# A change to a kernel

A Trainium2 kernel in Tile. Each change is traced through the code before it is run; then its result is given, and at the end why.

## The kernel

This version passes the check below. Lines that stand in the diff are not repeated here, as marked.

~~~python
from collections import deque
from contextlib import ExitStack
import concourse.bass as bass
import concourse.tile as tile
from concourse import mybir
# ... lines 6 to 11 stand in the diff
AX = mybir.AxisListType
PSUM = bass.MemoryType.PSUM
P = 128
TS = 16
# ... lines 16 to 22 stand in the diff
    tc: tile.TileContext,
    x: bass.AP,
    h0: bass.AP,
    w_ih: bass.AP,
    w_hh: bass.AP,
    b_ih: bass.AP,
    b_hh: bass.AP,
    w_gate: bass.AP,
    w_gate_up: bass.AP,
    w_down: bass.AP,
    w_sh_gate_up: bass.AP,
    w_sh_down: bass.AP,
    out: bass.AP,
):
    nc = tc.nc
    B, T, D = x.shape
    G3 = w_ih.shape[1]
    E = w_gate.shape[1]
    IM = w_down.shape[1]
    ISH = w_sh_down.shape[0]
    NQ = D // P
    NB = T // TS
# ... lines 45 to 68 stand in the diff
    ps_t = ctx.enter_context(tc.tile_pool(name="ps_t", bufs=2, space=PSUM))
    ps_o = ctx.enter_context(tc.tile_pool(name="ps_o", bufs=1, space=PSUM))
    ctx.enter_context(tc.manual_schedule())
    x_tiles = {}
    def load_x(k, queue=nc.sync):
        xt = xpool.tile([P, D], F32, tag="x", name=f"x_{k}")
# ... lines 75 to 81 stand in the diff
            w_ih[:, g * D : (g + 1) * D].rearrange("(q p) n -> p q n", p=P),
# ... lines 83 to 96 stand in the diff
    wg = wts.tile([P, NQ, E], F32, name="wg")
    wsu = [wts.tile([P, NQ, 2, IM], F32, name=f"wsu_{c}") for c in range(NSH)]
    wsd = [wts.tile([P, NF, D], F32, name=f"wsd_{c}") for c in range(NSH)]
    def load_shared():
        nc.sync.dma_start(wg, w_gate.rearrange("(q p) e -> p q e", p=P))
        up = w_sh_gate_up.rearrange("(q p) (two c f) -> p q two c f", p=P, two=2, f=IM)
        down = w_sh_down.rearrange("(c f p) n -> c p f n", p=P, f=NF)
        for c in range(NSH):
# ... lines 105 to 110 stand in the diff
    seeds_n = const.tile([P, SC, P], F32, name="seeds_n")
    seed_hn = const.tile([P, P], F32, name="seed_hn")
# ... lines 113 to 121 stand in the diff
    nc.gpsimd.memset(before, 0.0)
    nc.gpsimd.memset(upto, 0.0)
    for e in range(E):
# ... lines 125 to 147 stand in the diff
            dram.tile([4, B, TS, P], F32, name=f"gid_n_{i}"),
            dram.tile([4, B, TS, 2 * P], F32, name=f"gid_rz_{i}"),
        ]
        for i in range(2)
    ]
    nc.vector.tensor_tensor(
        bias[:, 0 : 2 * D], bias[:, 0 : 2 * D], bias_h, ALU.add
    )
    b_hn = b_hh[2 * D : G3].rearrange("(q j i) -> j q i", q=NQ, j=4)
    for j in range(4):
        nc.gpsimd.dma_start(
# ... lines 159 to 173 stand in the diff
        n = ps.shape[-1]
        nc.tensor.matmul(ps, seeds[0][:, 0, 0:P], seeds[0][:, 0, 0:n], start=True, stop=True)
    xT_of = {}
    def transpose_x(k):
        ps = ps_t.tile([P, NQ, P], F32, tag="tp", name=f"xTp_{k}")
        for q in range(NQ):
            nc.tensor.transpose(ps[:, q, :], x_tiles[k][:, q * P : (q + 1) * P], ident)
        xT = two.tile([P, NQ, P], F32, tag="xT", name=f"xT_{k}", bufs=1)
        nc.scalar.copy(xT, ps)
        xT_of[k] = xT
    def project(k, g):
        box = {}
        def piece(q):
            if q == 0:
                box["ps"] = ps_mm.tile([P, D], F32, tag="mm", name=f"gip_{k}_{g}")
            ps = box["ps"]
            nc.tensor.matmul(
                ps,
                xT_of[k][:, q, :],
                wih[:, q, g * D : (g + 1) * D],
                start=(q == 0),
                stop=(q == NQ - 1),
            )
            if q < NQ - 1:
                return
            nc.vector.tensor_tensor(
                gi[:, :, g, :].rearrange("p j (q i) -> p j q i", i=32),
                ps.rearrange("p (q j i) -> p j q i", j=4, i=32),
                bias[:, g * D : (g + 1) * D].rearrange("p (q j i) -> p j q i", j=4, i=32),
                ALU.add,
            )
            if g > 0:
                to = gi_dram[k % 2][g % 2].rearrange("j b t n -> (b t) j n")
                if g == 1:
                    nc.sync.dma_start(to.rearrange("p j (a n) -> p j a n", a=2), gi[:, :, 0:2, :])
                else:
                    nc.sync.dma_start(to, gi[:, :, 2, :])
                    projected.add(k)
        return [(MM, lambda q=q: piece(q)) for q in range(NQ)]
    projected = set()
    def load_seeds(c):
        k, o = divmod(c * SC, TS)
        assert k in projected
        steps = slice(o, o + SC)
        for tile_, src in zip((seeds_n, seeds[c % NS]), gi_dram[k % 2]):
            for j in range(4):
                nc.sync.dma_start(tile_[32 * j : 32 * j + B], src[j, :, steps, :])
    def turn_seeds(c):
        nT_of[c] = two.tile([P, SC, NQ, 32], F32, tag="nT", name=f"nT_{c}", bufs=1)
        nc.vector.transpose(
            nT_of[c].rearrange("p t q b -> p (t q b)"), seeds_n.rearrange("p t a -> p (t a)")
        )
    nT_of = {}
    def open_gates(n, part):
        c, t = divmod(n, SC)
        if part == 0:
            nc.scalar.copy(ps_rz, seeds[c % NS][:, t, 0 : 2 * P])
        else:
            nc.scalar.copy(ps_n, seed_hn)
    whh_v = whh.rearrange("p q (a j i) -> p q a j i", j=4, i=32)
    hc_of = {}
    def step(n):
        k, t = divmod(n, TS)
        c, ts = divmod(n, SC)
        hT, new = states[n % NH], states[(n + 1) % NH][:, :, 0:B]
        for ps, lo, hi in ((ps_rz, 0, 2 * NQ), (ps_n, 2 * NQ, 3 * NQ)):
            for q in range(NQ):
                for j in range(4):
                    nc.tensor.matmul(
                        ps[32 * j : 32 * j + B, :].rearrange("p (a i) -> p a i", i=32),
                        hT[:, q, 0:B],
                        whh_v[:, q, lo:hi, j, :],
                        start=False,
                        stop=(q == NQ - 1),
                        skip_group_check=True,
                    )
        gT = state.tile([P, 2 * NQ, 32], F32, tag="gT", name=f"gT_{n}")
        nc.vector.transpose(gT.rearrange("p a b -> p (a b)"), ps_rz)
        rz = state.tile([P, 2 * NQ, B], F32, tag="rz", name=f"rz_{n}")
        nc.scalar.activation(rz, gT[:, :, 0:B], AF.Sigmoid)
        if n + 1 < T:
            open_gates(n + 1, 0)
        gn = state.tile([P, NQ, 32], F32, tag="gn", name=f"gn_{n}")
        nc.vector.transpose(gn.rearrange("p a b -> p (a b)"), ps_n)
        nt = state.tile([P, NQ, B], F32, tag="nt", name=f"nt_{n}")
        nc.vector.tensor_tensor(nt, gn[:, :, 0:B], rz[:, 0:NQ, :], ALU.mult)
        nc.vector.tensor_tensor(nt, nT_of[c][:, ts, :, 0:B], nt, ALU.add)
        nn = state.tile([P, NQ, B], F32, tag="nn", name=f"nn_{n}")
        nc.scalar.activation(nn, nt, AF.Tanh)
        if n + 1 < T:
            open_gates(n + 1, 1)
        omz = state.tile([P, NQ, B], F32, tag="omz", name=f"omz_{n}")
        nc.vector.tensor_scalar(omz, rz[:, NQ:, :], -1.0, 1.0, ALU.mult, ALU.add)
        zh = state.tile([P, NQ, B], F32, tag="zh", name=f"zh_{n}")
        nc.vector.tensor_tensor(zh, rz[:, NQ:, :], hT[:, :, 0:B], ALU.mult)
        nc.vector.tensor_tensor(nn, omz, nn, ALU.mult)
        nc.vector.tensor_tensor(new, nn, zh, ALU.add)
        if t == 0:
            hc_of[k] = two.tile([P, NQ, P], F32, tag="hc", name=f"hc_{k}")
        nc.gpsimd.tensor_copy(
# ... lines 274 to 281 stand in the diff
        for q in range(NQ):
            nc.tensor.matmul(ps, hc[:, q, :], wg[:, q, :], start=(q == 0), stop=(q == NQ - 1))
        lg = two.tile([P, E], F32, tag="lg", name=f"lg_{k}")
        nc.scalar.copy(lg, ps)
        lg_of[k] = lg
    def order_experts(k):
        lg = lg_of[k]
        of_j = lg.unsqueeze(1).broadcast_to([P, E, E])
        of_e = lg.unsqueeze(2).broadcast_to([P, E, E])
        gt = two.tile([P, E, E], F32, tag="gt", name=f"gt_{k}", bufs=1)
        eq = two.tile([P, E, E], F32, tag="eq", name=f"eq_{k}", bufs=1)
        nc.vector.tensor_tensor(gt, of_j, of_e, ALU.is_gt)
        nc.vector.tensor_tensor(eq, of_j, of_e, ALU.is_equal)
        nc.vector.tensor_tensor(eq, eq, before, ALU.mult)
        nc.vector.tensor_tensor(gt, gt, eq, ALU.add)
        rank = two.tile([P, E], F32, tag="rank", name=f"rank_{k}")
        nc.vector.tensor_reduce(rank, gt, AX.X, ALU.add)
        rank_of[k] = rank
    def weigh(k):
        lg, rank = lg_of.pop(k), rank_of.pop(k)
# ... lines 302 to 309 stand in the diff
        nc.vector.tensor_tensor(gap8, ch[:, 0, :], ch[:, 1, :], ALU.subtract)
# ... lines 311 to 363 stand in the diff
        for q in range(NQ):
# ... lines 365 to 449 stand in the diff
            for f in range(NF):
                nc.tensor.transpose(ps[:, f, :], box["act"][:, f * P : (f + 1) * P], ident)
            actT = two.tile([P, NF, P], F32, tag="actT", name=f"actT_{name}")
            nc.scalar.copy(actT, ps)
            box["actT"] = actT
        def down(f):
            done(f, box["actT"][:, f, :], w_down_(f))
        return (
            [(NQ * TR, before_)] if before_ else [],
            [(MM, lambda q=q: up(q)) for q in range(NQ)],
            [(NF * TR, turn)],
            [(MM, lambda f=f: down(f)) for f in range(NF)],
        )
    def into_block(k, order, n):
        def done(f, lhs, rhs):
            if order == 0 and f == 0:
                po_of[k] = ps_o.tile([P, D], F32, tag="po", name=f"po_{k}")
            last = order == n - 1 and f == NF - 1
            nc.tensor.matmul(po_of[k], lhs, rhs, start=(order == 0 and f == 0), stop=last)
# ... lines 469 to 483 stand in the diff
            {},
# ... lines 485 to 600 stand in the diff
        last, oldest = under_way["up"], under_way["turn"]
        ups = last[1] if last else []
        queue.extend(stages[0] if stages else [])
        queue.extend(ups[: NQ // 2])
        queue.extend(oldest[2] if oldest else [])
# ... lines 606 to 618 stand in the diff
            work()
    nc.vector.transpose(states[0].rearrange("p q b -> p (q b)"), h.rearrange("p q i -> p (q i)"))
    for c in range(NS):
        load_seeds(c)
        if c == 0:
            turn_seeds(0)
# ... lines 625 to 631 stand in the diff
            at.setdefault(t, []).append((cost, work))
# ... lines 633 to 674 stand in the diff
            step(n)
            if (n + 1) % SC == 0 and n + 1 < T:
                turn_seeds((n + 1) // SC)
                if (n + 1) // SC + NS - 1 < T // SC:
# ... lines 679 to 686 stand in the diff
            later_on = sum(cost for s, pieces in at.items() if s >= t for cost, _ in pieces)
# ... lines 688 to 714 stand in the diff
]
_OUTS = [((8, 256, 512), "float32")]
def kernel(**inputs):
    import numpy as _np
    import concourse.bacc as _bacc
    import concourse.tile as _tile
    from concourse import mybir as _mybir
    from concourse.bass_utils import run_bass_kernel_spmd as _run
    nc = _bacc.Bacc("TRN2", target_bir_lowering=False, num_devices=1)
    arrays, args = {}, []
    for name in _INS:
        a = _np.ascontiguousarray(inputs[name])
        arrays[f"in_{name}_dram"] = a
        args.append(nc.dram_tensor(f"in_{name}_dram", a.shape, _mybir.dt.from_np(a.dtype), kind="ExternalInput").ap())
    for i, (shape, dtype) in enumerate(_OUTS):
        dt = _mybir.dt.from_np(_np.dtype(dtype))
        args.append(nc.dram_tensor(f"out_{i}_dram", shape, dt, kind="ExternalOutput").ap())
    with _tile.TileContext(nc) as tc:
        kernel_body(tc, *args)
    r = _run(nc, [arrays], core_ids=[0])
    return r.results[0]["out_0_dram"]
~~~

## The check

Each version is built for the chip and then run in the instruction-level simulator with its race detector on. The run must end, and the outputs must be finite and agree with the reference within bounds. A version can fail by a data race, a semaphore race, a deadlock, NaN or inf, wrong values, a read of memory that it has not written, or a refusal by the build. The simulator fills memory that was never written with NaN and refuses most reads of bytes that still belong to an earlier tile. Tile gives a tile its slot at its first write; tiles of one tag take their slots in the order in which the code first writes them, while other ready work may be reordered; a deadlock over slots is found when the kernel is built.

## Change 1, to the kernel above

~~~diff
--- before.py
+++ after.py
@@ -6,6 +6,7 @@
 from concourse.masks import make_identity, make_upper_triangular
 from concourse._compat import with_exitstack
 F32 = mybir.dt.float32
+BF16 = mybir.dt.bfloat16
 I32 = mybir.dt.int32
 AF = mybir.ActivationFunctionType
 ALU = mybir.AluOpType
@@ -16,7 +17,6 @@
 SC = 4
 NS = 2
 NH = 4
-WINDOWS = (8, 7)
 @with_exitstack
 def kernel_body(
     ctx: ExitStack,
@@ -45,24 +45,17 @@
     NSH = ISH // IM
     NF = IM // P
     assert B * TS == P and D == 512 and G3 == 3 * D and IM == 256 and ISH % IM == 0
-    ends = [sum(WINDOWS[: w + 1]) for w in range(len(WINDOWS))]
-    assert ends[-1] < NB
-    WT = max(WINDOWS) * P
-    NT = (2 * WT - E) // P + E
-    NM = WT // P
-    n_tiles = [(2 * w * P - E) // P + E for w in WINDOWS]
-    def window_of(k):
-        return next((w for w, e in enumerate(ends) if k < e), None)
+    NTOK = B * T
+    NT = (2 * NTOK - E) // P + E
+    NM = NTOK // P
+    NW = NQ + NF
+    assert NT <= P and E * NW == 2 * 2 * 3 * NQ
     const = ctx.enter_context(tc.tile_pool(name="const", bufs=1))
     wts = ctx.enter_context(tc.tile_pool(name="wts", bufs=1))
-    up_pool = ctx.enter_context(tc.tile_pool(name="up", bufs=3))
-    down_pool = ctx.enter_context(tc.tile_pool(name="down", bufs=4))
-    xpool = ctx.enter_context(tc.tile_pool(name="xpool", bufs=4))
-    one = ctx.enter_context(tc.tile_pool(name="one", bufs=1))
+    xpool = ctx.enter_context(tc.tile_pool(name="xpool", bufs=3))
     state = ctx.enter_context(tc.tile_pool(name="state", bufs=1))
     two = ctx.enter_context(tc.tile_pool(name="two", bufs=2))
     three = ctx.enter_context(tc.tile_pool(name="three", bufs=2))
-    kept = ctx.enter_context(tc.tile_pool(name="kept", bufs=2 * max(WINDOWS) + 2))
     dram = ctx.enter_context(tc.tile_pool(name="dram", bufs=1, space=bass.MemoryType.DRAM))
     ps_gru = ctx.enter_context(tc.tile_pool(name="ps_gru", bufs=1, space=PSUM))
     ps_mm = ctx.enter_context(tc.tile_pool(name="ps_mm", bufs=3, space=PSUM))
@@ -75,7 +68,9 @@
         queue.dma_start(xt, x[:, k * TS : (k + 1) * TS, :])
         x_tiles[k] = xt
     load_x(0, nc.scalar)
-    wih = wts.tile([P, NQ, G3], F32, name="wih")
+    we = wts.tile([P, E, NW, D], F32, name="we")
+    wih = we[:, E - 2 : E].rearrange("p e w n -> p (e w n)").rearrange("p (q n) -> p q n", q=NQ)
+    whh = we[:, E - 4 : E - 2].rearrange("p e w n -> p (e w n)").rearrange("p (q n) -> p q n", q=NQ)
     for g in range(3):
         nc.sync.dma_start(
             wih[:, :, g * D : (g + 1) * D],
@@ -83,14 +78,13 @@
         )
     bias = const.tile([P, G3], F32, name="bias")
     nc.gpsimd.dma_start(bias, b_ih.partition_broadcast(P))
-    bias_h = up_pool.tile([P, 2 * D], F32, tag="wu", name="bias_h")
+    bias_h = we[:, 0, 0:2].rearrange("p w n -> p (w n)")
     nc.gpsimd.dma_start(bias_h, b_hh[0 : 2 * D].partition_broadcast(P))
     h = state.tile([P, NQ, 32], F32, name="h")
     nc.vector.memset(h, 0.0)
     h0v = h0.rearrange("b (q j i) -> b j q i", q=NQ, j=4)
     for j in range(4):
         nc.gpsimd.dma_start(h[32 * j : 32 * j + B], h0v[:, j])
-    whh = wts.tile([P, NQ, G3], F32, name="whh")
     for q in range(NQ):
         nc.sync.dma_start(whh[:, q, :], w_hh[q * P : (q + 1) * P, :])
     load_x(1)
@@ -105,6 +99,9 @@
             for two_i in range(2):
                 nc.sync.dma_start(wsu[c][:, :, two_i, :], up[:, :, two_i, c, :])
             nc.sync.dma_start(wsd[c], down[c])
+    def load_expert(e):
+        nc.sync.dma_start(we[:, e, 0:NQ], w_gate_up[e].rearrange("(q p) n -> p q n", p=P))
+        nc.sync.dma_start(we[:, e, NQ:NW], w_down[e].rearrange("(f p) n -> p f n", p=P))
     ident = const.tile([P, P], F32, name="ident")
     make_identity(nc, ident)
     seeds = [const.tile([P, SC, 2 * P], F32, name=f"seeds_{i}") for i in range(NS)]
@@ -113,9 +110,9 @@
     states = [const.tile([P, NQ, 32], F32, name=f"hT_{i}") for i in range(NH)]
     for st in [*seeds, seeds_n, seed_hn, *states]:
         nc.vector.memset(st, 0.0)
-    tri = const.tile([P, P], F32, name="tri")
+    tri = const.tile([P, P], BF16, name="tri")
     make_upper_triangular(nc, tri, val=1.0, diag=False)
-    ones = const.tile([P, P], F32, name="ones")
+    ones = const.tile([P, P], BF16, name="ones")
     nc.gpsimd.memset(ones, 1.0)
     before = const.tile([P, E, E], F32, name="before")
     upto = const.tile([P, E, E], F32, name="upto")
@@ -125,23 +122,24 @@
         if e:
             nc.gpsimd.memset(before[:, e, 0:e], 1.0)
         nc.gpsimd.memset(upto[:, e, 0 : e + 1], 1.0)
-    def counting(name, step, n, channel=0, pool=const):
-        i = pool.tile([P, n], I32, tag="wd" if pool is down_pool else f"{name}_i", name=f"{name}_i")
-        nc.gpsimd.iota(i, [[step, n]], base=0, channel_multiplier=channel)
-        f = pool.tile([P, n], F32, tag="wd" if pool is down_pool else name, name=name)
+    def counting(name, n, base, step, channel):
+        i = const.tile([P, n], I32, name=f"{name}_i")
+        nc.gpsimd.iota(i, [[step, n]], base=base, channel_multiplier=channel)
+        f = const.tile([P, n], F32, name=name)
         nc.vector.tensor_copy(f, i)
         return f
-    part = counting("part", 0, 1, channel=1)
-    first_place = counting("first_place", WT, E)
-    full = counting("full", P, NM)
-    entry = const.tile([P, 2, 2], F32, name="entry")
-    vacant = up_pool.tile([P, P, 2], F32, tag="wu", name="vacant")
-    along = counting("along", 1, P, pool=down_pool)
-    nc.vector.memset(vacant[:, :, 0], 0.0)
-    nc.vector.tensor_scalar(vacant[:, :, 1], along, 2.0 * WT, None, ALU.add)
-    for i in range(2):
-        nc.vector.tensor_scalar(entry[:, i, 0:1], part, 1.0, None, ALU.add)
-        nc.vector.tensor_scalar(entry[:, i, 1:2], part, float(i * WT), None, ALU.add)
+    part = counting("part", 1, 0, 0, 1)
+    first_place = counting("first_place", E, 0, NTOK, 0)
+    full = counting("full", NM, 0, P, 0)
+    behind = counting("behind", NB, NTOK - 1, -P, -1)
+    ahead = counting("ahead", NB, 1 - NTOK, P, 1)
+    row_of = counting("row_of", 1, 0, 0, 1)
+    seq_i = const.tile([P, 1], I32, name="seq_i")
+    nc.gpsimd.iota(seq_i, [[0, 1]], base=0, channel_multiplier=1)
+    nc.vector.tensor_scalar(seq_i, seq_i, TS.bit_length() - 1, None, ALU.arith_shift_right)
+    nc.vector.tensor_scalar(seq_i, seq_i, T - TS, None, ALU.mult)
+    nc.vector.tensor_tensor(row_of, row_of, seq_i, ALU.add)
+    said = [const.tile([P, E, 2], F32, name=f"said_{i}") for i in range(2)]
     gi = const.tile([P, 4, 3, P], F32, name="gi")
     gi_dram = [
         [
@@ -159,15 +157,12 @@
             seed_hn[32 * j : 32 * j + B].rearrange("p (q i) -> p q i", i=32),
             b_hn[j].partition_broadcast(B),
         )
-    windows = range(len(WINDOWS))
-    rows = [dram.tile([1 + n * P, D], F32, name=f"rows_{w}") for w, n in enumerate(WINDOWS)]
-    results = [dram.tile([2 * WT + P, D], F32, name=f"results_{w}") for w in windows]
-    lists = [dram.tile([E * NM + 1, P, 2], F32, name=f"list_{w}") for w in windows]
-    none = up_pool.tile([1, D], F32, tag="wu", name="none")
-    nc.gpsimd.memset(none, 0.0)
-    for w in windows:
-        nc.gpsimd.dma_start(rows[w][0:1, :], none)
-        nc.gpsimd.dma_start(lists[w][:, :, :], vacant[0 : E * NM + 1])
+    rows = dram.tile([B, T, D], F32, name="rows")
+    listed = dram.tile([E * NM + 1, P, 2], F32, name="listed")
+    idle = const.tile([P, 2], F32, name="idle")
+    nc.vector.memset(idle, 0.0)
+    nc.vector.tensor_copy(idle[:, 0:1], row_of)
+    nc.gpsimd.dma_start(listed[E * NM], idle)
     ps_rz = ps_gru.tile([P, 2 * P], F32, name="ps_rz")
     ps_n = ps_gru.tile([P, P], F32, name="ps_n")
     for ps in (ps_rz, ps_n):
@@ -274,8 +269,8 @@
             hc_of[k].rearrange("p q (b t) -> p q b t", t=TS)[:, :, :, t], new
         )
     MM, TR = 0.86, 0.12
-    lg_of, rank_of, chosen, any_of, weight_of, comb_of = {}, {}, {}, {}, {}, {}
-    places_of, count_of = {}, {}
+    lg_of, rank_of, comb_of, any_of, places_of = {}, {}, {}, {}, {}
+    count = const.tile([P, E], BF16, name="count")
     def choose(k):
         hc = hc_of[k]
         ps = ps_mm.tile([P, E], F32, tag="mm", name=f"lgp_{k}")
@@ -302,8 +297,7 @@
         ch = two.tile([P, 2, E], F32, tag="ch", name=f"ch_{k}")
         for i in range(2):
             nc.vector.tensor_scalar(ch[:, i, :], rank, float(i), None, ALU.is_equal)
-        chosen[k] = ch
-        any_ = two.tile([P, E], F32, tag="any", name=f"any_{k}")
+        any_ = two.tile([P, E], BF16, tag="any", name=f"any_{k}")
         nc.vector.tensor_tensor(any_, ch[:, 0, :], ch[:, 1, :], ALU.add)
         any_of[k] = any_
         gap8 = two.tile([P, E], F32, tag="gap8", name=f"gap8_{k}")
@@ -311,53 +305,44 @@
         nc.vector.tensor_tensor(gap8, gap8, lg, ALU.mult)
         gap = two.tile([P, 1], F32, tag="gap", name=f"gap_{k}")
         nc.vector.tensor_reduce(gap, gap8, AX.X, ALU.add)
-        w2 = kept.tile([P, 2], F32, tag="w2", name=f"w2_{k}")
+        w2 = two.tile([P, 2], F32, tag="w2", name=f"w2_{k}")
         nc.scalar.activation(w2[:, 0:1], gap, AF.Sigmoid)
         nc.scalar.activation(w2[:, 1:2], gap, AF.Sigmoid, scale=-1.0)
-        weight_of[k] = w2
-    def combine_weights(k):
-        ch, w2 = chosen.pop(k), weight_of.pop(k)
-        comb = two.tile([P, E], F32, tag="comb", name=f"comb_{k}", bufs=1)
+        comb = two.tile([P, E], F32, tag="comb", name=f"comb_{k}")
         nc.vector.tensor_scalar(comb, ch[:, 0, :], w2[:, 0:1], None, ALU.mult)
         nc.vector.scalar_tensor_tensor(comb, ch[:, 1, :], w2[:, 1:2], comb, ALU.mult, ALU.add)
         comb_of[k] = comb
     def give_places(k):
-        w = window_of(k)
-        ch = chosen.pop(k)
         any_ = any_of.pop(k)
-        new = w not in count_of
-        if new:
-            count_of[w] = two.tile([P, E], F32, tag="count", name=f"count_{w}")
         ps = ps_mm.tile([P, E], F32, tag="mm", name=f"posp_{k}")
-        nc.tensor.matmul(ps, tri, any_, start=True, stop=new)
-        if not new:
-            nc.tensor.matmul(ps, ones, count_of[w], start=False, stop=True)
+        nc.tensor.matmul(ps, tri, any_, start=True, stop=(k == 0))
+        if k:
+            nc.tensor.matmul(ps, ones, count, start=False, stop=True)
         place = two.tile([P, E], F32, tag="place", name=f"place_{k}")
         nc.vector.tensor_tensor(place, ps, first_place, ALU.add)
-        nc.vector.tensor_tensor(ch, ch, place.unsqueeze(1).broadcast_to([P, 2, E]), ALU.mult)
-        plf = two.tile([P, 2], F32, tag="plf", name=f"plf_{k}")
-        nc.vector.tensor_reduce(plf, ch, AX.X, ALU.add)
-        pl = two.tile([P, 2], I32, tag="pl", name=f"pl_{k}")
-        nc.vector.tensor_copy(pl, plf)
-        said = two.tile([P, 2, 2], F32, tag="said", name=f"said_{k}")
-        nc.vector.tensor_scalar(said, entry, float(first_token(k)), None, ALU.add)
-        places_of[k] = pl, said
-        if new:
-            nc.vector.tensor_copy(count_of[w], any_)
+        last = two.tile([P, E], F32, tag="last", name=f"last_{k}")
+        nc.vector.tensor_scalar(
+            last, any_, ahead[:, k : k + 1], behind[:, k : k + 1], ALU.mult, ALU.add
+        )
+        pl = two.tile([P, E], I32, tag="pl", name=f"pl_{k}")
+        nc.vector.tensor_tensor(pl, place, last, ALU.add)
+        places_of[k] = pl
+        nc.vector.tensor_scalar(
+            said[k % 2][:, :, 0], row_of.broadcast_to([P, E]), float(k * TS), None, ALU.add
+        )
+        nc.vector.tensor_copy(said[k % 2][:, :, 1], comb_of.pop(k))
+        if k:
+            nc.vector.tensor_tensor(count, count, any_, ALU.add)
         else:
-            nc.vector.tensor_tensor(count_of[w], count_of[w], any_, ALU.add)
-    def first_token(k):
-        w = window_of(k)
-        return (k - ends[w] + WINDOWS[w]) * P
+            nc.vector.tensor_copy(count, any_)
     def send_rows(k):
-        w, f = window_of(k), first_token(k)
         hc = hc_of[k]
-        pl, said = places_of.pop(k)
-        for i in range(2):
+        pl = places_of.pop(k)
+        for e in range(E):
             nc.gpsimd.indirect_dma_start(
-                out=lists[w].rearrange("r p v -> (r p) v"),
-                out_offset=bass.IndirectOffsetOnAxis(ap=pl[:, i : i + 1], axis=0),
-                in_=said[:, i, :],
+                out=listed.rearrange("r p v -> (r p) v"),
+                out_offset=bass.IndirectOffsetOnAxis(ap=pl[:, e : e + 1], axis=0),
+                in_=said[k % 2][:, e, :],
                 in_offset=None,
             )
         ps = ps_t.tile([P, D], F32, tag="tp", name=f"hrp_{k}")
@@ -365,85 +350,78 @@
             nc.tensor.transpose(ps[:, q * P : (q + 1) * P], hc[:, q, :], ident)
         hr = two.tile([P, D], F32, tag="y", name=f"hr_{k}")
         nc.scalar.copy(hr, ps)
-        nc.sync.dma_start(rows[w][1 + f : 1 + f + P, :], hr)
-    steer_of, rows_of, laid = {}, {}, {}
-    def small(shape, tag, w, dtype=F32, bufs=1):
-        return two.tile([P, *shape], dtype, tag=tag, name=f"{tag}_{w}", bufs=bufs)
-    def lay_tiles(w, part_no):
+        nc.sync.dma_start(rows[:, k * TS : (k + 1) * TS, :], hr)
+    laid = {}
+    def small(shape, tag, dtype=F32):
+        return two.tile([P, *shape], dtype, tag=tag, name=tag, bufs=1)
+    def lay_tiles(part_no):
         if part_no == 0:
-            ps = ps_mm.tile([P, E], F32, tag="mm", name=f"cntp_{w}")
-            nc.tensor.matmul(ps, ones, count_of[w], start=True, stop=True)
-            cnt = small([E], "cnt", w)
+            ps = ps_mm.tile([P, E], F32, tag="mm", name="cntp")
+            nc.tensor.matmul(ps, ones, count, start=True, stop=True)
+            cnt = small([E], "cnt")
             nc.vector.tensor_copy(cnt, ps)
-            laid["cnt"] = cnt
-        elif part_no == 1:
-            cnt = laid["cnt"]
-            more = small([E, NM], "more", w)
+            more = small([E, NM], "more")
             nc.vector.tensor_tensor(
                 more,
                 cnt.unsqueeze(2).broadcast_to([P, E, NM]),
                 full.unsqueeze(1).broadcast_to([P, E, NM]),
                 ALU.is_gt,
             )
-            nt = small([E], "nte", w)
+            nt = small([E], "nte")
             nc.vector.tensor_reduce(nt, more, AX.X, ALU.add)
-            ee = small([E, E], "ee", w)
+            ee = small([E, E], "ee")
             nc.vector.tensor_tensor(ee, upto, nt.unsqueeze(1).broadcast_to([P, E, E]), ALU.mult)
-            cum = small([E], "cum", w)
+            cum = small([E], "cum")
             nc.vector.tensor_reduce(cum, ee, AX.X, ALU.add)
-            laid.update(nt=nt, cum=cum)
-        elif part_no == 2:
-            past = small([E], "past", w)
-            nc.vector.tensor_scalar(past, laid["cum"], part, None, ALU.is_le)
-            ex = small([1], "ex", w)
+            past = small([E], "past")
+            nc.vector.tensor_scalar(past, cum, part, None, ALU.is_le)
+            ex = small([1], "ex")
             nc.vector.tensor_reduce(ex, past, AX.X, ALU.add)
-            nc.vector.tensor_tensor(past, past, laid["nt"], ALU.mult)
-            no = small([1], "no", w)
+            spread = small([NT], "spread", BF16)
+            nc.vector.tensor_scalar(spread, ident[:, 0:NT], ex, None, ALU.mult)
+            nc.vector.tensor_tensor(past, past, nt, ALU.mult)
+            no = small([1], "no")
             nc.vector.tensor_reduce(no, past, AX.X, ALU.add)
             nc.vector.tensor_tensor(no, part, no, ALU.subtract)
             nc.vector.scalar_tensor_tensor(no, ex, float(NM), no, ALU.mult, ALU.add)
-            at = small([1], "at", w, I32)
+            at = small([1], "at", I32)
             nc.vector.tensor_scalar(at, no, float(E * NM), None, ALU.min)
-            got = small([P, 2], "listed", w)
+            got = small([P, 2], "got")
             nc.gpsimd.indirect_dma_start(
                 out=got.rearrange("i p v -> i (p v)"),
                 out_offset=None,
-                in_=lists[w].rearrange("r p v -> r (p v)"),
+                in_=listed.rearrange("r p v -> r (p v)"),
                 in_offset=bass.IndirectOffsetOnAxis(ap=at, axis=0),
             )
-            spread = small([NT], "spread", w)
-            nc.vector.tensor_scalar(spread, ident[:, 0:NT], ex, None, ALU.mult)
             laid.update(spread=spread, got=got)
-        elif part_no == 3:
-            ps = ps_mm.tile([P, NT], F32, tag="mm", name=f"exp_{w}")
+        elif part_no == 1:
+            ps = ps_mm.tile([P, NT], F32, tag="mm", name="exp")
             nc.tensor.matmul(ps, ones, laid["spread"], start=True, stop=True)
-            steer = small([NT], "steer", w, I32, bufs=2)
+            steer = small([NT], "steer", I32)
             nc.vector.tensor_scalar(steer, ps, float(E - 1), None, ALU.min)
-            steer_of[w] = steer
+            laid["steer"] = steer
         else:
-            ps = ps_t.tile([P, 2, P], F32, tag="tp", name=f"listp_{w}")
+            ps = ps_t.tile([P, 2, P], F32, tag="tp", name="listp")
             for v in range(2):
                 nc.tensor.transpose(ps[:, v, :], laid["got"][:, :, v], ident)
-            ix = small([2, NT], "ix", w, I32, bufs=2)
-            nc.vector.tensor_copy(ix, ps[:, :, 0:NT])
-            rows_of[w] = ix
-            laid.clear()
+            row = small([NT], "row", I32)
+            nc.vector.tensor_copy(row, ps[:, 0, 0:NT])
+            share = small([NT], "share")
+            nc.vector.tensor_copy(share, ps[:, 1, 0:NT])
+            laid.update(row=row, share=share)
     po_of = {}
-    def gated(ps, act, weight=None):
+    def gated(ps, act):
         nc.scalar.activation(act, ps[:, 0:IM], AF.Sigmoid)
-        if weight is None:
-            nc.vector.tensor_tensor(act, ps[:, 0:IM], act, ALU.mult)
-        else:
-            nc.vector.scalar_tensor_tensor(act, ps[:, 0:IM], weight, act, ALU.mult, ALU.mult)
+        nc.vector.tensor_tensor(act, ps[:, 0:IM], act, ALU.mult)
         nc.vector.tensor_tensor(act, ps[:, IM : 2 * IM], act, ALU.mult)
-    def unit(name, box, lhs, w_up, w_down_, weight, done, before_=None):
+    def unit(name, box, lhs, w_up, w_down_, done, before_=None):
         def up(q):
             if q == 0:
                 box["ps"] = ps_mm.tile([P, 2 * IM], F32, tag="mm", name=f"gu_{name}")
             nc.tensor.matmul(box["ps"], lhs(q), w_up(q), start=(q == 0), stop=(q == NQ - 1))
             if q == NQ - 1:
                 act = three.tile([P, IM], F32, tag="act", name=f"act_{name}")
-                gated(box["ps"], act, weight and weight())
+                gated(box["ps"], act)
                 box["act"] = act
         def turn():
             ps = ps_t.tile([P, NF, P], F32, tag="tp", name=f"actTp_{name}")
@@ -469,15 +447,8 @@
             if last:
                 xt = x_tiles.pop(k)
                 nc.vector.tensor_tensor(xt, po_of.pop(k), xt, ALU.add)
-                if window_of(k) is None:
-                    store(k, xt)
-                else:
-                    sum_dram[k] = dram.tile([P, D], F32, name=f"sum_{k}")
-                    nc.sync.dma_start(sum_dram[k][:, :], xt)
+                nc.sync.dma_start(out[:, k * TS : (k + 1) * TS, :], xt)
         return done
-    sum_dram = {}
-    def store(k, xt):
-        nc.sync.dma_start(out[:, k * TS : (k + 1) * TS, :], xt)
     def shared_unit(k, c, n):
         return unit(
             f"s{c}_{k}",
@@ -485,116 +456,65 @@
             lambda q: hc_of[k][:, q, :],
             lambda q: wsu[c][:, q].rearrange("p two f -> p (two f)"),
             lambda f: wsd[c][:, f, :],
-            None,
             into_block(k, c, n),
         )
-    def dense_unit(k, e, n):
+    xr_of = {}
+    def fetch_rows(i):
+        if i < NT:
+            xr_of[i] = two.tile([P, D], F32, tag="xr", name=f"xr_{i}")
+            nc.gpsimd.indirect_dma_start(
+                out=xr_of[i],
+                out_offset=None,
+                in_=rows.rearrange("b t d -> (b t) d"),
+                in_offset=bass.IndirectOffsetOnAxis(ap=laid["row"][:, i : i + 1], axis=0),
+            )
+    def tile_unit(i):
         box = {}
-        def fetch():
-            box["wu"] = up_pool.tile([P, NQ, 2 * IM], F32, tag="wu", name=f"wue_{e}")
-            box["wd"] = down_pool.tile([P, NF, D], F32, tag="wd", name=f"wde_{e}")
-            nc.sync.dma_start(box["wu"], w_gate_up[e].rearrange("(q p) n -> p q n", p=P))
-            nc.sync.dma_start(box["wd"], w_down[e].rearrange("(f p) n -> p f n", p=P))
-        fetches.append((box, fetch))
-        return unit(
-            f"e{e}_{k}",
-            box,
-            lambda q: hc_of[k][:, q, :],
-            lambda q: box["wu"][:, q, :],
-            lambda f: box["wd"][:, f, :],
-            lambda: comb_of[k][:, e : e + 1],
-            into_block(k, NSH + e, n),
-            before_=lambda: next_fetch(box),
-        )
-    fetches = deque()
-    def next_fetch(box=None, ahead=1):
-        if box is not None:
-            assert fetches[0][0] is box, "order of units"
-            fetches.popleft()
-        for n, (b, f) in enumerate(list(fetches)[:ahead]):
-            if "wu" not in b:
-                f()
-            if n == 0 and "rows" in b:
-                b.pop("rows")()
-    def tile_unit(w, i):
-        box = {}
-        def fetch_rows():
-            box["xr"] = two.tile([P, D], F32, tag="xr", name=f"xr_{w}_{i}")
-            nc.gpsimd.indirect_dma_start(
-                out=box["xr"],
-                out_offset=None,
-                in_=rows[w][:, :],
-                in_offset=bass.IndirectOffsetOnAxis(ap=rows_of[w][:, 0, i : i + 1], axis=0),
-            )
-        box["rows"] = fetch_rows
-        def fetch():
-            box["wu"] = up_pool.tile([P, NQ, 2 * IM], F32, tag="wu", name=f"wut_{w}_{i}")
-            box["wd"] = down_pool.tile([P, NF, D], F32, tag="wd", name=f"wdt_{w}_{i}")
-            e = nc.values_load(
-                steer_of[w][0:1, i : i + 1],
-                engines=(mybir.EngineType.SP,),
-                min_val=0,
-                max_val=E - 1,
-            )
-            nc.sync.dma_start(
-                box["wu"],
-                w_gate_up[bass.ds(e, 1)].rearrange("o (q p) n -> p (o q) n", p=P),
-            )
-            nc.sync.dma_start(
-                box["wd"],
-                w_down[bass.ds(e, 1)].rearrange("o (f p) n -> p (o f) n", p=P),
-            )
         def before_():
-            ps = ps_t.tile([P, NQ, P], F32, tag="tp", name=f"xrTp_{w}_{i}")
+            ps = ps_t.tile([P, NQ, P], F32, tag="tp", name=f"xrTp_{i}")
+            xr = xr_of.pop(i)
             for q in range(NQ):
-                nc.tensor.transpose(ps[:, q, :], box["xr"][:, q * P : (q + 1) * P], ident)
-            xrT = two.tile([P, NQ, P], F32, tag="xrT", name=f"xrT_{w}_{i}")
+                nc.tensor.transpose(ps[:, q, :], xr[:, q * P : (q + 1) * P], ident)
+            xrT = two.tile([P, NQ, P], F32, tag="xrT", name=f"xrT_{i}")
             nc.scalar.copy(xrT, ps)
             box["xrT"] = xrT
-            next_fetch(box)
+            fetch_rows(i + 2)
+        def weights(w):
+            if "e" not in box:
+                box["e"] = nc.values_load(
+                    laid["steer"][0:1, i : i + 1],
+                    engines=(mybir.EngineType.PE,),
+                    min_val=0,
+                    max_val=E - 1,
+                )
+            return we[:, bass.ds(box["e"], 1), w, :].rearrange("p o n -> p (o n)")
         def done(f, lhs, rhs):
             if f == 0:
-                box["y"] = ps_mm.tile([P, D], F32, tag="mm", name=f"yp_{w}_{i}")
+                box["y"] = ps_mm.tile([P, D], F32, tag="mm", name=f"yp_{i}")
             nc.tensor.matmul(box["y"], lhs, rhs, start=(f == 0), stop=(f == NF - 1))
             if f == NF - 1:
-                y = two.tile([P, D], F32, tag="y", name=f"y_{w}_{i}")
-                nc.vector.tensor_copy(y, box["y"])
+                y = two.tile([P, D], F32, tag="y", name=f"y_{i}")
+                nc.vector.tensor_scalar(
+                    y, box["y"], laid["share"][:, i : i + 1], None, ALU.mult
+                )
                 nc.gpsimd.indirect_dma_start(
-                    out=results[w][:, :],
+                    out=out.rearrange("b t d -> (b t) d"),
                     out_offset=bass.IndirectOffsetOnAxis(
-                        ap=rows_of[w][:, 1, i : i + 1], axis=0
+                        ap=laid["row"][:, i : i + 1], axis=0
                     ),
                     in_=y,
                     in_offset=None,
+                    compute_op=ALU.add,
                 )
-        fetches.append((box, fetch))
         return unit(
-            f"t{i}_{w}",
+            f"t{i}",
             box,
             lambda q: box["xrT"][:, q, :],
-            lambda q: box["wu"][:, q, :],
-            lambda f: box["wd"][:, f, :],
-            None,
+            lambda q: weights(q),
+            lambda f: weights(NQ + f),
             done,
             before_=before_,
         )
-    def collect(k):
-        box = {}
-        def gather():
-            box["x"] = two.tile([P, D], F32, tag="sum", name=f"sumx_{k}", bufs=1)
-            nc.sync.dma_start(box["x"], sum_dram[k][:, :])
-            w, f = window_of(k), first_token(k)
-            for i in range(2):
-                box[i] = one.tile([P, D], F32, tag=f"got{i}", name=f"got{i}_{k}")
-                nc.sync.dma_start(box[i], results[w][i * WT + f : i * WT + f + P, :])
-        def add():
-            xt, w2 = box["x"], weight_of.pop(k)
-            for i in range(2):
-                nc.vector.scalar_tensor_tensor(
-                    xt, box[i], w2[:, i : i + 1], xt, ALU.mult, ALU.add
-                )
-            store(k, xt)
-        return gather, add
     queue = deque()
     under_way = {"up": None, "turn": None}
     def feed(stages):
@@ -606,13 +526,9 @@
         queue.extend(ups[NQ // 2 :])
         queue.extend(oldest[3] if oldest else [])
         under_way.update(up=stages, turn=last)
-    FIRST = object()
     def fill():
         while queue:
             queue.popleft()[1]()
-    later = deque()
-    def then(work):
-        queue.append((0.0, work))
     transpose_x(0)
     for g in range(3):
         for _, work in project(0, g):
@@ -625,7 +541,6 @@
     for part_no in range(2):
         open_gates(0, part_no)
     load_shared()
-    tiles = deque()
     for k in range(NB):
         at = {}
         def when(t, cost, work):
@@ -633,42 +548,22 @@
         if k + 1 < NB:
             when(0, 0.65, lambda k=k: transpose_x(k + 1))
         if k > 0:
-            steps_ = ((choose, 0.95), (order_experts, 0), (weigh, 0), (give_places, 0.9), (send_rows, 0.9))
+            steps_ = ((choose, 0.95), (order_experts, 0), (weigh, 0), (give_places, 0.3), (send_rows, 0.9))
             for t, (f, cost) in enumerate(steps_):
                 when(t, cost, lambda f=f, k=k: f(k - 1))
-        opens = k in ends
-        if opens:
-            w = ends.index(k)
-            for s in range(5):
-                when(s + 4, 0.4, lambda w=w, s=s: lay_tiles(w, s))
-            when(9, 0, lambda: next_fetch(ahead=2))
-            last = k + (WINDOWS[w + 1] if w + 1 < len(WINDOWS) else 1)
-            assert not tiles
-            tiles.extend(tile_unit(w, i) for i in range(n_tiles[w]))
-            dense = [dense_unit(NB - 1, e, NSH + E) for e in range(E)] if last == NB else []
-        n_now = -(-len(tiles) // (last - k)) if tiles else 0
-        mine = [tiles.popleft() for _ in range(n_now)]
-        others = [project(k + 1, g) for g in range(3)] if k + 1 < NB else []
+        if 1 <= k <= E - 4:
+            when(6, 0, lambda k=k: load_expert(k - 1))
+        if k == NB - 1:
+            for e in (E - 2, E - 1):
+                when(6, 0, lambda e=e: load_expert(e))
+        order = [project(k + 1, g) for g in range(3)] if k + 1 < NB else []
         if k > 0:
-            others += [shared_unit(k - 1, c, NSH) for c in range(NSH)]
-        order = list(others)
-        for i, m in enumerate(mine):
-            at_ = len(order) if opens else (i + 1) * len(others) // (len(mine) + 1) + i
-            order.insert(at_, m)
+            order += [shared_unit(k - 1, c, NSH) for c in range(NSH)] + [None]
         for u in order:
-            if opens and mine and u is mine[0]:
-                queue.append((0.0, FIRST))
             if isinstance(u, list):
                 queue.extend(u)
             else:
                 feed(u)
-        if order and order[-1] is others[-1] and k > 0:
-            feed(None)
-        if mine and not tiles:
-            for _ in range(2):
-                feed(None)
-            for kk in range(ends[w] - WINDOWS[w], ends[w]):
-                then(lambda kk=kk: later.extend(collect(kk)))
         over = 0.0
         for t in range(TS):
             n = k * TS + t
@@ -679,8 +574,6 @@
                     load_seeds((n + 1) // SC + NS - 1)
             if t == TS - 4 and k + 2 < NB:
                 load_x(k + 2)
-            if later:
-                later.popleft()()
             for _, work in at.get(t, ()):
                 work()
             left = max(1, (TS if k else TS - SC - 1) - t)
@@ -688,27 +581,33 @@
             room = (sum(cost for cost, _ in queue) + later_on) / left - over
             room -= sum(cost for cost, _ in at.get(t, ()))
             while queue and room > 0.5 * MM:
-                cost, work = queue[0]
-                if work is FIRST:
-                    if t < 11:
-                        break
-                else:
-                    work()
-                    room -= cost
-                queue.popleft()
+                cost, work = queue.popleft()
+                work()
+                room -= cost
             over = max(-room, 0.0) * (left > 1)
         fill()
     k = NB - 1
-    choose(k)
-    order_experts(k)
-    weigh(k)
-    combine_weights(k)
-    for u in [*(shared_unit(k, c, NSH + E) for c in range(NSH)), *dense, None, None]:
-        if later:
-            later.popleft()()
+    for e in (E - 4, E - 3):
+        load_expert(e)
+    routing = [lambda f=f: f(k) for f in (choose, order_experts, weigh, give_places, send_rows)]
+    routing += [lambda s=s: lay_tiles(s) for s in range(3)]
+    routing += [lambda i=i: fetch_rows(i) for i in range(2)]
+    for u in [*(shared_unit(k, c, NSH) for c in range(NSH)), None, None]:
+        feed(u)
+    spent, due, share = 0.0, 0.0, sum(cost for cost, _ in queue) / len(routing)
+    while queue:
+        if routing and spent >= due:
+            routing.pop(0)()
+            due += share
+        cost, work = queue.popleft()
+        work()
+        spent += cost
+    while routing:
+        routing.pop(0)()
+    for u in [*(tile_unit(i) for i in range(NT)), None, None]:
         feed(u)
         fill()
-    assert not later and not fetches and not any(under_way.values())
+    assert not any(under_way.values())
 _INS = [
     "x", "cond_2048", "L0_cond_W_ih", "L0_cond_W_hh", "L0_cond_b_ih", "L0_cond_b_hh",
     "L0_ffn_w_gate", "L0_ffn_w_gate_up", "L0_ffn_w_down", "L0_ffn_w_sh_gate_up", "L0_ffn_w_sh_down",
~~~

### Trace

**1. The diff, in order.**
- Header: `BF16` is added and `WINDOWS` removed.
- Pools `up`, `down`, `one` and `kept` go, and `xpool` drops from 4 to 3 slots.
- `wih`, `whh` and `bias_h` become views of a resident `we`, and `load_expert` is added.
- `tri` and `ones` become BF16. `counting` is rewritten, `row_of` and `idle` are added, and `said`, `rows` and `listed` take the place of the old `said`, `rows` and `lists`.
- Routing: `comb` moves into `weigh`, every expert gets a place for every token, and `send_rows` issues E scatters.
- `lay_tiles` has three parts and gives `row` and `share`.
- `into_block` stores straight to `out`. `tile_unit` reads `we` at a register offset and adds into `out` by indirect DMA.
- Block loop: only projections and shared units remain, with one `None` per block. The routed tiles run in a tail.

**2. Shapes.** B=8, T=256, D=512, so NQ=4, NB=16 and NF=2. The new assert needs E*6 = 48, so E=8. NTOK=2048, NT = 4088//128 + 8 = 39 and NM=16. `we[:, 6:8]` holds 2·6·512 = 6144 elements, equal to 4·1536, so the `wih` view fits; `whh` takes `we[:, 4:6]` likewise.

**3. Space.** `we` takes 8·6·512·4 = 98304 bytes per partition. It replaces 24+24+24+16 = 88 KiB of old tiles. `xpool` gives back 2 KiB, `one` 4 KiB and `sum` 2 KiB, with `kept` and the BF16 halves giving a little more. `got` was already there as `listed`. Growth is about nil. ISH is not printed, so no total is formed.

**4. Are the weights overwritten too soon?** `load_expert(0..3)` runs in blocks 1 to 4 and touches `we[:, 0:4]`; only `bias_h` lived there, and it is read in setup. Experts 6 and 7 load in block 15. The last `project` is that of block 15, queued in block 14 and emptied by `fill()`. Experts 4 and 5 load after `step(255)`. These are accesses to one tile, whose overlaps Tile orders.

**5. Places.** For token i = 128k+p, `behind` is 2047−i and `ahead` is i−2047. A chosen token gets `last` = 0 and place e·2048+c, where c counts the chosen tokens before it. An unchosen one gets e·2048 + 2047 − (i−c), filling from the end. Each expert's 2048 entries are thus a permutation, all written, with greatest offset 16383 in 16512 entries. Weights of unchosen tokens are 0 through `comb`. Row 128 is filled by `idle`. No gather reads unwritten list bytes.

**6. Row numbers.** p = 16b+t, and `seq_i` = (p>>4)·240, so `row_of` = 256b+t; adding k·16 gives the row in `(b t)`. Within a tile the rows are distinct, so the repeated-index hazard that the Trainium skill's DMA page describes for scatters is avoided inside one DMA.

**7. BF16.** `any_` is 0 or 1, `count` at most 16 and `ex` at most 8, all exact. Both operands of each counting matmul are BF16, and sums form in FP32 PSUM. `ps` from `ones` and `spread` gives `ex` per column, clipped to 7. `at` is clipped to 128. The arithmetic holds.

**8. Additions into `out`.** The base rows come from `nc.sync.dma_start(out[:, ...], xt)`, and later `compute_op=ALU.add` reads and writes the same bytes from the gpsimd queue. The skill's DMA page says an accumulating DMA must wait for the earlier DMA's semaphore. `out` is a kernel argument and not a pool tile, and nothing printed shows whether its history is tracked. This remains open as a possible race.

**9. Life of an x tile.** Does the third slot come free in time? `load_x(k + 2)` is written at t = 12 of block k. `x_k` is last used in `into_block` of the last shared unit: the add, then the store on `nc.sync`.

`feed` queues the ups of the unit fed one call earlier, and the turn and downs of the unit fed two calls earlier. In block 1 the order is the projections, the shared units of block 0, then one `None`. Of the final shared unit, that last `feed(None)` queues only the ups, and leaves it in `under_way["turn"]`. Its turn and downs are queued by the first shared `feed` of block 2, behind 12 projection pieces. The store of `x_0` therefore lies in block 2, whatever NSH is.

**10. Slots by hand.** `x_0`, `x_1` and `x_2` (block 0, t=12) take slots 0, 1 and 2. In block 1 at t=12 comes `load_x(3)`. With three slots it needs that of `x_0`, which is not released until the block 2 store. Both DMAs are on the sync queue, the load written first.

With the former four slots `x_3` had an empty one. In block 2 `x_4` needed `x_0`, whose down matmuls sit just behind the projections and so come before the t=12 load.

**11. Could the load simply be delayed?** If only the sync DMAs were swapped, the tensor engine would still object. Block 2 at t=0 runs `transpose_x(3)` directly, ahead of the queue. It needs `x_3`, hence the slot of `x_0`. That slot needs the final down matmul into `po_0`, written later on the same engine.

The body runs under `tc.manual_schedule()`, whose name and hand pacing point to written order per engine. The chain closes: transpose of x_3, load of x_3, release of x_0, down matmul behind the transpose. With three slots and the code as written, it cannot open without free reordering of tensor work past the transpose.

**12. Tail.** The last block feeds two `None`s, so the shared sums finish. `fetch_rows(0)` and `fetch_rows(1)` come after the last `lay_tiles` part, and `xr` has two slots with its refill issued after the transposes. The register read by PE selects 0..7, within `we`. Nothing further fails here.

**13. Weighing.** The slot cycle of `xpool`, from block 1 at t=12 into block 2, would be met while the kernel is built, before any race on `out` could show. Routing arithmetic looks sound. The residual doubt is how freely instructions may be reordered under the manual schedule. The forecast is a deadlock over the x slots.

Verdict before the run: it deadlocks (chance of passing: 30 in 100).

### Result

The version deadlocked.

~~~text
DeadlockException: Deadlock detected!
Tile x_3_2020 (needed by I-2021, InstDMACopy from kernel.py::68) is waiting for a slot of tag 'x' of pool 'xpool' (bufs=3); all of that tag's slots are held by x_0_89, x_1_108, x_2_1013.
If the tiles on a line above must be live at the same time, raise bufs= for their tag or give some of them another tag.
  line 631, in kernel: with _tile.TileContext(nc) as tc:
~~~

## Trying a fix

Step 10 found this fault: `x_3_2020` is the load it describes, and `x_0_89`, `x_1_108` and `x_2_1013` hold the slots of `bufs=3`. The change's cut of `xpool` is at fault, so the repair restores its fourth slot and keeps the new schedule.

~~~diff
--- before.py
+++ after.py
@@ -53,5 +53,5 @@
     const = ctx.enter_context(tc.tile_pool(name="const", bufs=1))
     wts = ctx.enter_context(tc.tile_pool(name="wts", bufs=1))
-    xpool = ctx.enter_context(tc.tile_pool(name="xpool", bufs=3))
+    xpool = ctx.enter_context(tc.tile_pool(name="xpool", bufs=4))
     state = ctx.enter_context(tc.tile_pool(name="state", bufs=1))
     two = ctx.enter_context(tc.tile_pool(name="two", bufs=2))
~~~

`x_3` takes an empty slot, and `x_4` waits for `x_0`, whose store comes behind the projections in block 2, likely before t=12, as in the passing version. The slot costs 2048 bytes per partition. A total near 182 KiB is likely if NSH is 2, but that number is not printed. The larger risk is hidden so far: the ordering of the accumulating DMAs into `out`, and the register-indexed reads of `we`. Chance of passing: 77 in 100.

The patched version was refused by the build.

~~~text
ValueError: Not enough space for pool "three" with 2 kb per partition, max_allocated=0 in MemoryType.SB. There was 0.40625 kb per partition left
  Pool allocated at kernel.py:58
  line 632, in kernel: kernel_body(tc, *args)
~~~

### A second try, on top of the first

The run shows that the patch fell short in space: restoring the fourth x slot leaves 0.40625 KiB per partition, and pool `three` needs 2 KiB, two slots of `act` with 256 floats. The build stops 1.59375 KiB short, before slots are tried, so the deadlock's cure is not yet tested. The change made `we` resident at 96 KiB, which its other cuts only about pay for. The repair has to free that much without losing the x slot. `xrT` lives only in the tail and takes 4 KiB: two slots of 4 by 128 floats. `hc` has the same shape, pool and slot count, and every read of `hc_14` and `hc_15` is written before the first `tile_unit` is fed. Giving `xrT` the tag `hc` frees 4 KiB and keeps its two slots.

~~~diff
--- before.py
+++ after.py
@@ -476,5 +476,5 @@
             for q in range(NQ):
                 nc.tensor.transpose(ps[:, q, :], xr[:, q * P : (q + 1) * P], ident)
-            xrT = two.tile([P, NQ, P], F32, tag="xrT", name=f"xrT_{i}")
+            xrT = two.tile([P, NQ, P], F32, tag="hc", name=f"xrT_{i}")
             nc.scalar.copy(xrT, ps)
             box["xrT"] = xrT
~~~

Pool `two` shrinks by 4 KiB, so 4.40625 KiB stand before `three` takes 2. `xrT_0` waits for `hc_14` and `xrT_1` for `hc_15`, whose shared units and `send_rows` are already written, so no slot cycle forms. The x deadlock should stay closed with four slots. What remains is whether base stores and successive accumulating DMAs into `out` are ordered, and whether a fault in the tail shows only now. Chance of passing: 82 in 100.

The patched version passed the check.

The run confirms that four x slots break the cycle and that the space then fits; it was not run on a chip. The first hunk alone was refused, and the second was not run alone; it leaves the x slots as they are. The patch cures the fault and gives up the smaller `xpool`; `xrT` now also waits on `hc` tiles. The first try's "total near 182 KiB" rested on a guessed NSH, and the refusal showed far less room. A second `None` per block with `load_x` after `fill()` is an untested alternative.

## Why change 1 failed

By the check's statement, tiles of one tag take slots in written order, so a load written before the release it needs can wait for ever if its engine keeps that order. That `manual_schedule()` does so is likely. The first kernel had the same lag, covered by its fourth slot.

Space is a second limit: each tag takes its slot count times its largest tile for as long as its pool is open, here the whole kernel. Tiles whose lives do not overlap can share a tag, as those of `hc` and `xrT` do.

On a chip. The build stops while the instructions are being ordered, so no program exists and nothing reaches a chip.

The trace in hindsight. The forecast was right. Steps 9 and 10 decided it, and the patched version bears them out. Recounted, NT = 39, greatest offset 16383 of 16512, 12 projection pieces and the 98304 bytes of `we` all hold.

Step 11 rested on a reading of `tc.manual_schedule()`; the deadlock agrees with it. Step 3 formed no total because ISH is not printed. The first try's refusal supplies the margin: with three x slots the pools fit with 0.40625 KiB to spare, too little for a fourth slot of 2 KiB unless something else shrinks.

Step 8's doubt, the accumulate into `out` after the base store, is not settled by the failing build. The patched version has the same lines and passed with the race detector on.

To carry over. When a change lowers `bufs` of a tag, count the tiles loaded before the oldest one's last use is written, including work that a software pipeline defers into the next block. If the next load is written before that last use, see whether the last use, or work that it depends on, stands on any engine that keeps written order behind the load or behind work that needs it. If it does, let the slots cover that load as well, or change the written order; if not, the load likely only waits. Before adding a slot back, count the space left, and look for tags whose tiles are never live together.
